# A change to a kernel

A Trainium2 kernel in Tile. Each change is traced through the code before it is run; then its result is given, and at the end why.

## The reference

~~~python
import numpy as np
import jax
import jax.numpy as jnp
def _softmax(x, axis=-1):
    return jax.nn.softmax(x, axis=axis)
def _gelu(x):
    return jax.nn.gelu(x, approximate=True)
def _silu(x):
    return jax.nn.silu(x)
def _sigmoid(x):
    return jax.nn.sigmoid(x)
def _layernorm(x, axis=-1, eps=1e-05):
    m = jnp.mean(x, axis=axis, keepdims=True)
    v = jnp.var(x, axis=axis, keepdims=True)
    return (x - m) / jnp.sqrt(v + eps)
def _scatter_add(tgt, idx, src, axis=0):
    return tgt.at[idx].add(src)
def _segment_sum(src, seg, n):
    return jax.ops.segment_sum(src, seg, n)
kernel_name = 'mk_adaln_d1_jaxref_r4_f00bca'
def setup_inputs(seed: int=0):
    np.random.seed(seed)
    _w = jnp.asarray
    def _L0_attn_setup():
        import jax, jax.numpy as jnp
        import numpy as np
        EPS = 1e-08
        def _combine(c1, c2):
            a1, b1 = c1
            a2, b2 = c2
            return (a1 * a2, a2 * b1 + b2)
        key = jax.random.key(seed)
        ks = jax.random.split(key, 5)
        B, S, D = (4, 512, 256)
        H = 2 * D
        x = jax.random.normal(ks[0], (B, S, D), dtype=jnp.float32)
        rms_scale = jnp.ones((D,), dtype=jnp.float32)
        split_scale = jax.random.uniform(ks[1], (D,), dtype=jnp.float32)
        W_K = jax.random.normal(ks[2], (D, H), dtype=jnp.float32) * D ** (-0.5)
        W_ugg = jax.random.normal(ks[3], (D, 3 * H), dtype=jnp.float32) * D ** (-0.5)
        W_out = jax.random.normal(ks[4], (H, D), dtype=jnp.float32) * H ** (-0.5)
        return {'x': x, 'rms_scale': rms_scale, 'split_scale': split_scale, 'W_K': W_K, 'W_ugg': W_ugg, 'W_out': W_out}
    _L0_attn_in = _L0_attn_setup()
    def _L0_ffn_setup():
        import jax, jax.numpy as jnp
        import numpy as np
        N_EMBED = 256
        FFN_HIDDEN = 1024
        NUM_EXPERTS = 8
        TOP_K = 2
        key = jax.random.key(seed)
        ks = jax.random.split(key, 8)
        d, f, E = (N_EMBED, FFN_HIDDEN, NUM_EXPERTS)
        s_d = 1.0 / np.sqrt(d)
        s_f = 1.0 / np.sqrt(f)
        return {'x': jax.random.normal(ks[0], (2, 512, d), dtype=jnp.float32), 'Wg': jax.random.uniform(ks[1], (d, E), jnp.float32, -s_d, s_d), 'bg': jax.random.uniform(ks[2], (E,), jnp.float32, -s_d, s_d), 'W1': jax.random.uniform(ks[3], (E, d, f), jnp.float32, -s_d, s_d), 'b1': jax.random.uniform(ks[4], (E, f), jnp.float32, -s_d, s_d), 'W2': jax.random.uniform(ks[5], (E, f, d), jnp.float32, -s_f, s_f), 'b2': jax.random.uniform(ks[6], (E, d), jnp.float32, -s_f, s_f)}
    _L0_ffn_in = _L0_ffn_setup()
    _L0_c = _w((lambda *s: np.random.randn(*s).astype(np.float32) * 0.05)(4, 256))
    _L0_wmod = _w((lambda *s: np.random.randn(*s).astype(np.float32) * 0.05)(256, 6 * 256) * 256 ** (-0.5))
    _d = {'L0_attn_x': _L0_attn_in['x'], 'L0_attn_rms_scale': _L0_attn_in['rms_scale'], 'L0_attn_split_scale': _L0_attn_in['split_scale'], 'L0_attn_W_K': _L0_attn_in['W_K'], 'L0_attn_W_ugg': _L0_attn_in['W_ugg'], 'L0_attn_W_out': _L0_attn_in['W_out'], 'L0_ffn_Wg': _L0_ffn_in['Wg'], 'L0_ffn_bg': _L0_ffn_in['bg'], 'L0_ffn_W1': _L0_ffn_in['W1'], 'L0_ffn_b1': _L0_ffn_in['b1'], 'L0_ffn_W2': _L0_ffn_in['W2'], 'L0_ffn_b2': _L0_ffn_in['b2'], 'L0_c': _L0_c, 'L0_wmod': _L0_wmod}
    _x0 = _d['L0_attn_x']
    _d['L0_attn_x'] = jax.random.normal(jax.random.fold_in(jax.random.key(seed), 1), (4, 1024, 256), dtype=_x0.dtype)
    del _x0
    return _d
def reference(L0_attn_x, L0_attn_rms_scale, L0_attn_split_scale, L0_attn_W_K, L0_attn_W_ugg, L0_attn_W_out, L0_ffn_Wg, L0_ffn_bg, L0_ffn_W1, L0_ffn_b1, L0_ffn_W2, L0_ffn_b2, L0_c, L0_wmod):
    def _L0_attn_ref(x, rms_scale, split_scale, W_K, W_ugg, W_out):
        import jax, jax.numpy as jnp
        import numpy as np
        EPS = 1e-08
        def _combine(c1, c2):
            a1, b1 = c1
            a2, b2 = c2
            return (a1 * a2, a2 * b1 + b2)
        B, S, D = x.shape
        residual = x
        norm = jnp.linalg.norm(x, axis=-1, keepdims=True) * D ** (-0.5)
        xn = rms_scale * x / (norm + EPS) * split_scale
        K = jax.nn.sigmoid(xn @ W_K)
        u, g_in, g_out = jnp.split(xn @ W_ugg, 3, axis=-1)
        u = u * jax.nn.sigmoid(g_in) * (1.0 - K)
        g_out = jax.nn.sigmoid(g_out)
        Kshift = jnp.concatenate([jnp.zeros_like(K[:, :1]), K[:, :-1]], axis=1)
        _, outputs = jax.lax.associative_scan(_combine, (Kshift, u), axis=1)
        y = outputs * g_out @ W_out
        return y + residual
    def _L0_ffn_ref(x, Wg, bg, W1, b1, W2, b2):
        import jax, jax.numpy as jnp
        import numpy as np
        N_EMBED = 256
        FFN_HIDDEN = 1024
        NUM_EXPERTS = 8
        TOP_K = 2
        gate_scores = jax.nn.softmax(x @ Wg + bg, axis=-1)
        topk_scores, topk_idx = jax.lax.top_k(gate_scores, TOP_K)
        topk_scores = topk_scores / (jnp.sum(topk_scores, axis=-1, keepdims=True) + 1e-08)
        onehot = jax.nn.one_hot(topk_idx, NUM_EXPERTS, dtype=x.dtype)
        combine_w = jnp.einsum('bsk,bske->bse', topk_scores, onehot)
        output = jnp.zeros_like(x)
        for e in range(NUM_EXPERTS):
            h = jax.nn.gelu(x @ W1[e] + b1[e])
            y = h @ W2[e] + b2[e]
            output = output + y * combine_w[..., e:e + 1]
        return output
    x = L0_attn_x
    mod = (_silu(L0_c) @ L0_wmod).reshape(L0_c.shape[0], 6, 1, -1)
    sa, ca, ga, sb, cb, gb = (mod[:, 0], mod[:, 1], mod[:, 2], mod[:, 3], mod[:, 4], mod[:, 5])
    ga = (2 * (ga >= 0) - 1) * jnp.maximum(jnp.abs(ga), 0.25)
    gb = (2 * (gb >= 0) - 1) * jnp.maximum(jnp.abs(gb), 0.25)
    h = _layernorm(x, axis=-1) * (1 + ca) + sa
    x = x + ga * _L0_attn_ref(h, L0_attn_rms_scale, L0_attn_split_scale, L0_attn_W_K, L0_attn_W_ugg, L0_attn_W_out)
    h = _layernorm(x, axis=-1) * (1 + cb) + sb
    x = x + gb * _L0_ffn_ref(h, L0_ffn_Wg, L0_ffn_bg, L0_ffn_W1, L0_ffn_b1, L0_ffn_W2, L0_ffn_b2)
    return x
_drawn_inputs = setup_inputs
def setup_inputs(seed=0):
    import zlib
    import numpy as np
    out = dict(_drawn_inputs(seed))
    spreads = {'L0_attn_rms_scale': (1.0, 0.6)}
    factors = {'L0_attn_split_scale': 4.433,
     'L0_attn_W_K': 8.0,
     'L0_ffn_bg': 8.0,
     'L0_ffn_b1': 25.42,
     'L0_ffn_b2': 8.0}
    for name, (base, spread) in spreads.items():
        noise = np.random.default_rng([zlib.crc32(name.encode()), seed]).standard_normal(out[name].shape)
        drawn = base * np.exp(spread * noise) if base else spread * noise
        out[name] = jnp.asarray(drawn.astype(out[name].dtype))
    for name, factor in factors.items():
        out[name] = (out[name] * factor).astype(out[name].dtype)
    return out
~~~

## The kernel

This version passes the check below. Parts that the changes do not touch are left out, as marked.

~~~python
from contextlib import ExitStack
import concourse.bass as bass
import concourse.tile as tile
from concourse import mybir
from concourse.bass import IndirectOffsetOnAxis, ds, ts
from concourse.masks import make_identity
from concourse._compat import with_exitstack
F32 = mybir.dt.float32
I32 = mybir.dt.int32
AF = mybir.ActivationFunctionType
ALU = mybir.AluOpType
AX = mybir.AxisListType
PSUM = bass.MemoryType.PSUM
# ... lines 14 to 33 left out
):
    nc = tc.nc
    P = 128
    B, S, D = x.shape
    H = W_out.shape[0]
    E, _, F = W1.shape
    T = B * S
    KC = D // P
    HC = H // P
    FC = F // P
    NT = S // P
    TB = 512
    NB = S // TB
    NCH = T // TB
    TPB = TB // P
    TK = 256
    HK = TK // P
    LN_EPS = 1e-5
    RMS_EPS = 1e-8
    TOPK_EPS = 1e-8
# ... lines 54 to 60 stand in the diff
    hx = dram.tile([T, 2 * D], F32, tag="hx", name="hx")
    n_places = E * T + TK
    lists = dram.tile([n_places, 2], I32, tag="lists", name="lists")
    rows = dram.tile([B, 6, D], F32, tag="rows", name="rows")
    b1d = dram.tile([E, P, FC], F32, tag="b1d", name="b1d")
    out_rows = out.rearrange("b s d -> (b s) d")
    const = ctx.enter_context(tc.tile_pool(name="const", bufs=1))
    apool = ctx.enter_context(tc.tile_pool(name="attn", bufs=1))
    deep = ctx.enter_context(tc.tile_pool(name="deep", bufs=2))
    work = ctx.enter_context(tc.tile_pool(name="work", bufs=3))
# ... lines 71 to 78 stand in the diff
            engines={
                mybir.EngineType.PE, mybir.EngineType.DVE,
                mybir.EngineType.Activation, mybir.EngineType.SP,
            }
        )
    )
# ... lines 85 to 93 stand in the diff
        X[c_] = {"x": xb}
    setup_ctx = ctx.enter_context(ExitStack())
    setup = setup_ctx.enter_context(tc.tile_pool(name="setup", bufs=1))
    c_sb = setup.tile([B, D], F32, tag="c", name="c_sb")
    wmod_sb = setup.tile([P, KC, 6 * D], F32, tag="wmod", name="wmod_sb")
    b1_sb = setup.tile([E * FC, P], F32, tag="b1", name="b1_sb")
    rms_sb = setup.tile([P, KC], F32, tag="rms", name="rms_sb")
    split_sb = setup.tile([P, KC], F32, tag="split", name="split_sb")
    rs_sb = const.tile([P, KC], F32, tag="rs", name="rs_sb")
    wg_sb = const.tile([P, KC, E], F32, tag="wg", name="wg_sb")
    bg_sb = const.tile([P, E], F32, tag="bg", name="bg_sb")
    wmod_r = wmod.rearrange("(k p) m -> p k m", p=P)
    wu_r = W_ugg.rearrange("(k p) h -> p k h", p=P)
# ... lines 107 to 124 stand in the diff
    nc.gpsimd.memset(ones, 1.0)
    before = const.tile([P, P], F32, tag="before", name="before")
    nc.gpsimd.affine_select(
        before, ones, [[1, P]], ALU.is_gt, 0.0, base=0, channel_multiplier=-1
    )
    rank_of = const.tile([P, NT, E], F32, tag="rank_of", name="rank_of")
    head = const.tile([P, E], F32, tag="head", name="head")
# ... lines 132 to 134 left out
    again = const.tile([P, E, NT], F32, tag="again", name="again")
    nc.gpsimd.memset(again, 1.0)
    nc.gpsimd.memset(again[:, :, 0:1], 0.0)
    count = const.tile([P, E], F32, tag="count", name="count")
    nc.gpsimd.memset(count, 0.0)
    token = const.tile([P, NT], F32, tag="token", name="token")
    nc.gpsimd.iota(
        token, [[P, NT]], base=0, channel_multiplier=1, allow_small_or_imprecise_dtypes=True
    )
    number = const.tile([P, NJ], F32, tag="number", name="number")
# ... lines 145 to 152 stand in the diff
    nc.gpsimd.iota(pre[:, :, 0], [[1, n_pre]], base=0, channel_multiplier=n_pre % P)
    expo = const.tile([P, 2, TPB], F32, tag="expo", name="expo")
    nc.gpsimd.memset(expo[:, 0, :], -0.5)
    nc.gpsimd.memset(expo[:, 1, :], 0.5)
    def clamp_gate(g, what: str):
        shape = [g.shape[0], D]
        size = setup.tile(shape, F32, tag="size", name=f"size{what}")
        sign = setup.tile(shape, F32, tag="sign", name=f"sign{what}")
        nc.vector.tensor_scalar(size, g, -1.0, 0.25, ALU.mult, ALU.max)
        nc.vector.tensor_max(size, size, g)
        nc.vector.tensor_scalar(sign, g, 0.0, 2.0, ALU.is_ge, ALU.mult)
# ... lines 164 to 180 stand in the diff
    scT = setup.tile([P, KC, B], F32, tag="scT", name="scT")
    pt = ps_tr.tile([P, TB], F32, tag="tr", name="pt_c")
    for k in range(KC):
        nc.tensor.transpose(pt[:, k * B : (k + 1) * B], sc[:, ts(k, P)], ident[:B, :B])
# ... lines 185 to 194 stand in the diff
        for k in range(KC):
            nc.tensor.matmul(
                pm[:, :w],
                lhsT=scB[:, k, :],
                rhs=wmod_sb[:, k, ds(i * TB, w)],
                start=(k == 0),
                stop=(k == KC - 1),
# ... lines 202 to 236 stand in the diff
        nc.vector.tensor_copy(b1T.rearrange("p e c -> p (e c)"), pb[:, : E * FC])
# ... lines 238 to 248 stand in the diff
            nc.scalar.dma_start(
# ... lines 250 to 291 stand in the diff
            for t in range(TPB):
                nc.tensor.transpose(pt[:, ts(t, P)], src[:, t, ts(k, P)], ident)
            if scales:
                nc.scalar.activation(dst[:, k, :], pt, AF.Copy, scale=rs_sb[:, k : k + 1])
            else:
                nc.scalar.copy(dst[:, k, :], pt)
    def a_turn(c_):
# ... lines 299 to 313 stand in the diff
                    ps,
                    lhsT=w[:, k, col : col + P],
                    rhs=hT[:, k, :],
# ... lines 317 to 353 stand in the diff
            X[c_]["py"].append(py)
            for t in range(2):
# ... lines 356 to 377 stand in the diff
            )
# ... lines 379 to 397 stand in the diff
        hT = deep.tile([P, KC, TB], F32, tag="hT2", name=f"hT2_{c_}", bufs=1)
        X[c_]["hT2"] = hT
        transposes(X[c_]["h2"], hT, f"f{c_}", False)
    sh = [P, NT, E]
    def wide(v):
        return v.unsqueeze(2).broadcast_to((P, NT, E))
    def over(v):
        return v.unsqueeze(1).broadcast_to((P, NT, E))
    R = {}
    def f_gate(c_):
        b, i = divmod(c_, NB)
        if i == 0:
            R[b] = {"p": small.tile(sh, F32, tag="p", name=f"p_{b}")}
        hT = X[c_]["hT2"]
        pl = ps_tr.tile([P, TPB, E], F32, tag="tr", name=f"pl_{c_}")
        for n in range(TPB):
            for k in range(KC):
                nc.tensor.matmul(
                    pl[:, n, :],
                    lhsT=hT[:, k, ts(n, P)],
                    rhs=wg_sb[:, k, :],
                    start=(k == 0),
                    stop=(k == KC - 1),
                )
        nc.vector.tensor_add(
# ... lines 423 to 429 stand in the diff
            in_=what,
            in_offset=None,
            bounds_check=E * T - 1,
            oob_is_err=False,
        )
        for other in scattered[kind]:
            tc.declare_no_dep(ins.ins, other.ins, reason="other places")
        if kind == "in" and not scattered[kind]:
            wait_for(ins, scattered["out"])
        scattered[kind].append(ins)
    def r_softmax(b):
        p = R[b]["p"]
# ... lines 442 to 453 stand in the diff
        key = small.tile(sh, F32, tag="key", name=f"key_{b}")
        top = small.tile([P, NT], F32, tag="top", name=f"top_{b}")
        for r in range(2):
            src = p if r == 0 else rest
            nc.vector.tensor_reduce(best[r], src, AX.X, ALU.max)
            nc.vector.tensor_tensor(key, src, wide(best[r]), ALU.is_equal)
            nc.vector.tensor_mul(key, key, rank_of)
            nc.vector.tensor_reduce(top, key, AX.X, ALU.max)
            nc.vector.tensor_tensor(pick[r], key, wide(top), ALU.is_equal)
            if r == 0:
                nc.vector.scalar_tensor_tensor(rest, pick[0], -2.0, p, ALU.mult, ALU.add)
        R[b].update(pick=pick, best=best, key=key)
        chose = small.tile(sh, F32, tag="chose", name=f"chose_{b}")
        nc.vector.tensor_add(chose, pick[0], pick[1])
        upto = small.tile([P, E, NT], F32, tag="upto", name=f"upto_{b}")
        by_e = small.tile([P, E, NT], F32, tag="by_e", name=f"by_e_{b}")
# ... lines 470 to 482 left out
        R[b].update(chose=chose, earlier=earlier, ended=ended)
# ... lines 484 to 492 left out
    def r_rank_pe(b):
        chose = R[b]["chose"]
        pr = ps_tr.tile([P, NT + 1, E], F32, tag="tr", name=f"pr_{b}")
        flat = pr[:, :NT, :].rearrange("p n e -> p (n e)")
        nc.tensor.matmul(
            flat, lhsT=before, rhs=chose.rearrange("p n e -> p (n e)"), start=True, stop=False
        )
        nc.tensor.matmul(
            flat, lhsT=ones, rhs=R[b]["earlier"].rearrange("p n e -> p (n e)"),
            start=False, stop=True,
        )
        nc.tensor.matmul(pr[:, NT, :], lhsT=ones, rhs=R[b]["ended"], start=True, stop=True)
        R[b]["pr"] = pr
    def r_place(b):
# ... lines 507 to 510 left out
        if b == 0:
# ... lines 512 to 514 left out
            at = small.tile(shn, F32, tag="at", name="at", bufs=1)
# ... lines 516 to 536 left out
        for r in range(2):
            place = small.tile([P, NT], F32, tag=f"place{r}", name=f"place{r}_{b}")
# ... lines 539 to 544 left out
    def blocks_of(shift: float):
        what = f"{int(shift)}"
# ... lines 547 to 556 left out
    def table(cum, step, lead, n, what):
        tab = small.tile([P, 2, n], I32, tag=f"tab{what}", name=f"tab{what}", bufs=1)
        past = small.tile([P, n, E], F32, tag="past", name=f"past{what}", bufs=1)
        who = small.tile([P, n], F32, tag="who", name=f"who{what}", bufs=1)
        at = small.tile([P, n], F32, tag="atb", name=f"atb{what}", bufs=1)
# ... lines 562 to 580 left out
    def early_table():
        nb = blocks_of(0.0)
        cum = up_to(nb, "e")
        tab = table(cum, nb, None, NE, "e")
        left = small.tile([P, E], F32, tag="left", name="left", bufs=1)
        nc.vector.tensor_sub(left, nb, cum)
        nc.vector.tensor_scalar(left, left, float(NE), 0.0, ALU.add, ALU.max)
        nc.vector.tensor_tensor(done[:, :E], left, nb, ALU.min)
        return tab
    def late_table():
        nb = blocks_of(float(TK - 1))
        nc.vector.tensor_sub(nb, nb, done[:, :E])
        cum = up_to(nb, "l")
        step = small.tile([P, E], F32, tag="step", name="step", bufs=1)
        nc.vector.tensor_sub(step, done[:, :E], done[:, 1:])
        nc.vector.tensor_add(step, step, nb)
        return table(cum, step, done[:, 0:1], NJ - NE, "l")
# ... lines 598 to 601 left out
    BK = {}
    pools = {}
    def seen(j: int):
        return EARLY_B * S if j < NE else T
    def fetch(j: int, tab, i: int):
# ... lines 607 to 611 left out
        at = nc.values_load(
# ... lines 613 to 616 left out
        with nc.allow_non_contiguous_dma(reason="pairs of a list"):
            ld = nc.sync.dma_start(out=ent, in_=by_block[at])
        hb, gathers = [], []
# ... lines 620 to 637 left out
        BK[j] = dict(ent=ent, hb=hb, w1=w1, w2=w2, bb=bb, b2b=b2b, ld=ld, gathers=gathers, acc=[])
    def wait_for(ins, others):
        for other in others:
            tc.add_manual_dep(
                ins.ins, other.ins.name,
                mybir.DependencyInfo(mybir.DependencyClass.Sync, mybir.DependencyReason.DATA),
                reason="all of it is there",
            )
    def b_turn(j: int):
        hb = BK[j]["hb"]
        pt = ps_tr.tile([P, KC, TK], F32, tag="tr", name=f"ptx_{j}")
        for k in range(KC):
            for t in range(HK):
                nc.tensor.transpose(pt[:, k, ts(t, P)], hb[t][:, ts(k, P)], ident)
        xT = xpool.tile([P, KC, TK], F32, tag="xT", name=f"xT_{j}")
        nc.vector.tensor_copy(xT, pt)
        BK[j]["xT"] = xT
    def b_up(j: int):
        w1, bb, xT = (BK[j][n] for n in ("w1", "bb", "xT"))
        g = xpool.tile([P, FC, TK], F32, tag="g", name=f"g_{j}", bufs=1)
        BK[j]["g"] = g
        for f2 in range(FC // 2):
            ph = ps_mm.tile([P, 2, TK], F32, tag="mm", name=f"ph_{j}_{f2}")
            for u in range(2):
                fc = 2 * f2 + u
                for k in range(KC):
                    nc.tensor.matmul(
                        ph[:, u, :],
                        lhsT=w1[:, k, ts(fc, P)],
                        rhs=xT[:, k, :],
# ... lines 668 to 673 stand in the diff
    def b_down(j: int):
        g, w2, b2b, ent, hb = (BK[j][n] for n in ("g", "w2", "b2b", "ent", "hb"))
        for t in range(HK):
            py = ps_y.tile([P, D], F32, tag="y", name=f"pye_{j}_{t}")
            for fc in range(FC):
                nc.tensor.matmul(
                    py,
                    lhsT=g[:, fc, ts(t, P)],
                    rhs=w2[:, fc, :],
                    start=(fc == 0),
                    stop=(fc == FC - 1),
                )
            yb = xpool.tile([P, D], F32, tag="yb", name=f"yb_{j}_{t}", bufs=4)
            nc.vector.tensor_add(yb, py, b2b)
            nc.vector.scalar_tensor_tensor(
                yb, yb, ent[:, t, 1:2].bitcast(F32), hb[t][:, D:], ALU.mult, ALU.mult
            )
            BK[j]["acc"].append(
                nc.gpsimd.indirect_dma_start(
                    out=out_rows[: seen(j)],
                    out_offset=IndirectOffsetOnAxis(ap=ent[:, t, 0:1], axis=0),
                    in_=yb, in_offset=None, bounds_check=seen(j) - 1, oob_is_err=True,
# ... lines 696 to 809 stand in the diff
        b_down(j)
# ... lines 811 to 817 stand in the diff
    "L0_attn_W_out", "L0_ffn_Wg", "L0_ffn_bg", "L0_ffn_W1", "L0_ffn_b1", "L0_ffn_W2", "L0_ffn_b2",
    "L0_c", "L0_wmod",
]
_OUTS = [((4, 1024, 256), "float32")]
def kernel(**inputs):
# ... lines 823 to 829 left out
    for name in _INS:
        a = _np.ascontiguousarray(inputs[name])
        arrays[f"in_{name}_dram"] = a
        args.append(nc.dram_tensor(f"in_{name}_dram", a.shape, _mybir.dt.from_np(a.dtype), kind="ExternalInput").ap())
    for i, (shape, dtype) in enumerate(_OUTS):
        dt = _mybir.dt.from_np(_np.dtype(dtype))
        args.append(nc.dram_tensor(f"out_{i}_dram", shape, dt, kind="ExternalOutput").ap())
# ... lines 837 to 839 left out
    got = tuple(r.results[0][f"out_{i}_dram"] for i in range(len(_OUTS)))
    return got[0]
~~~

## The check

Each version is built for the chip and then run in the instruction-level simulator with its race detector on. The run must end, and the outputs must be finite and agree with the reference within bounds. A version can fail by a data race, a semaphore race, a deadlock, NaN or inf, wrong values, a read of memory that it has not written, or a refusal by the build. The simulator fills memory that was never written with NaN and refuses most reads of bytes that still belong to an earlier tile. Tile gives a tile its slot at its first write; tiles of one tag take their slots in the order in which the code first writes them, while other ready work may be reordered; a deadlock over slots is found when the kernel is built.

## Change 1, to the kernel above

~~~diff
--- before.py
+++ after.py
@@ -54,7 +54,7 @@
     FAR = float(1 << 20)
     NJ = (2 * T + E * (TK - 1)) // TK
     BPE = T // TK
-    NE = 6
+    NE = 8
     EARLY_B = 2
     assert NE <= (2 * EARLY_B * S - E * (TK - 1)) // TK
     dram = ctx.enter_context(tc.tile_pool(name="dram", bufs=1, space=bass.MemoryType.DRAM))
@@ -71,8 +71,8 @@
     small = ctx.enter_context(tc.tile_pool(name="small", bufs=2))
     xpool = ctx.enter_context(tc.tile_pool(name="blocks", bufs=2))
     ps_tr = ctx.enter_context(tc.tile_pool(name="ps_tr", bufs=2, space=PSUM))
-    ps_mm = ctx.enter_context(tc.tile_pool(name="ps_mm", bufs=3, space=PSUM))
-    ps_y = ctx.enter_context(tc.tile_pool(name="ps_y", bufs=3, space=PSUM))
+    ps_mm = ctx.enter_context(tc.tile_pool(name="ps_mm", bufs=4, space=PSUM))
+    ps_y = ctx.enter_context(tc.tile_pool(name="ps_y", bufs=2, space=PSUM))
     order = ctx.enter_context(ExitStack())
     order.enter_context(
         tc.manual_schedule(
@@ -85,9 +85,14 @@
     wk_sb = apool.tile([P, KC, H], F32, tag="wk", name="wk_sb")
     wu_sb = apool.tile([P, KC, 3 * H], F32, tag="wu", name="wu_sb")
     wo_sb = apool.tile([P, HC, D], F32, tag="wo", name="wo_sb")
+    kts = [
+        [apool.tile([P, TB + 1], F32, tag=f"kt{i}{hc}", name=f"kt{i}{hc}") for hc in range(HC)]
+        for i in range(NB)
+    ]
+    ends = [apool.tile([P, TB], F32, tag=f"s{hc}", name=f"s{hc}") for hc in range(HC)]
     X = {}
     def load_x(c_: int, eng):
-        xb = deep.tile([P, TPB, D], F32, tag="x", name=f"x_{c_}", bufs=4)
+        xb = deep.tile([P, TPB, D], F32, tag="x", name=f"x_{c_}", bufs=5)
         b, i = divmod(c_, NB)
         src = x[b].rearrange("(n p) d -> p n d", p=P)
         eng.dma_start(out=xb, in_=src[:, ts(i, TPB), :])
@@ -107,18 +112,13 @@
     nc.sync.dma_start(out=c_sb, in_=c)
     load_x(0, nc.scalar)
     nc.sync.dma_start(out=wmod_sb[:, :, : 2 * D], in_=wmod_r[:, :, : 2 * D])
-    with nc.allow_non_contiguous_dma(reason="a few hundred elements, once"):
-        nc.scalar.dma_start(out=rms_sb, in_=rms_scale.rearrange("(k p) -> p k", p=P))
-        nc.scalar.dma_start(out=split_sb, in_=split_scale.rearrange("(k p) -> p k", p=P))
+    nc.sync.dma_start(out=wmod_sb[:, :, 2 * D :], in_=wmod_r[:, :, 2 * D :])
     nc.sync.dma_start(out=wk_sb, in_=W_K.rearrange("(k p) h -> p k h", p=P))
     for g in (1, 0, 2):
         nc.sync.dma_start(out=wu_sb[:, :, ts(g, H)], in_=wu_r[:, :, ts(g, H)])
-    nc.sync.dma_start(out=wmod_sb[:, :, 2 * D :], in_=wmod_r[:, :, 2 * D :])
+    load_x(1, nc.sync)
     nc.sync.dma_start(out=wo_sb, in_=W_out.rearrange("(c p) d -> p c d", p=P))
-    load_x(1, nc.sync)
-    nc.scalar.dma_start(out=b1_sb, in_=b1.rearrange("e (c p) -> (e c) p", p=P))
-    nc.scalar.dma_start(out=wg_sb, in_=Wg.rearrange("(k p) e -> p k e", p=P))
-    nc.scalar.dma_start(out=bg_sb, in_=bg.rearrange("(o e) -> o e", o=1).broadcast_to((P, E)))
+    load_x(2, nc.sync)
     ident = const.tile([P, P], F32, tag="ident", name="ident")
     make_identity(nc, ident)
     ones = const.tile([P, P], F32, tag="ones", name="ones")
@@ -145,8 +145,8 @@
     nc.gpsimd.iota(
         number, [[1, NJ]], base=0, channel_multiplier=0, allow_small_or_imprecise_dtypes=True
     )
-    edge = const.tile([P, HC], F32, tag="edge", name="edge")
-    carry = const.tile([P, HC], F32, tag="carry", name="carry")
+    for hc in range(HC):
+        nc.gpsimd.memset(kts[0][hc][:, 0:1], 0.0)
     n_pre = n_places // P
     pre = setup.tile([P, n_pre, 2], I32, tag="pre", name="pre")
     nc.gpsimd.memset(pre, 0)
@@ -164,17 +164,23 @@
         nc.vector.scalar_tensor_tensor(g, sign, -1.0, size, ALU.add, ALU.mult)
     def stats(xb, what: str):
         st = small.tile([P, TPB, 6], F32, tag="st", name=f"st_{what}")
-        mv = small.tile([P, TPB, 2], F32, tag="mv", name=f"mv_{what}")
-        rstd = small.tile([P, TPB], F32, tag="rstd", name=f"rstd_{what}")
-        nmr = small.tile([P, TPB], F32, tag="nmr", name=f"nmr_{what}")
+        mv = small.tile([P, TPB, 2], F32, tag="mv", name=f"mv_{what}", bufs=4)
+        rstd = small.tile([P, TPB], F32, tag="rstd", name=f"rstd_{what}", bufs=4)
         for n in range(TPB):
             nc.vector.bn_stats(st[:, n, :], xb[:, n, :])
         for n in range(TPB):
             nc.vector.bn_aggr(mv[:, n, :], st[:, n, :])
         nc.vector.tensor_scalar_add(rstd, mv[:, :, 1], LN_EPS)
         nc.gpsimd.tensor_tensor(rstd, rstd, expo[:, 0, :], ALU.pow)
-        nc.vector.scalar_tensor_tensor(nmr, mv[:, :, 0], -1.0, rstd, ALU.mult, ALU.mult)
-        return rstd, nmr
+        return mv, rstd
+    def modulated(dst, xb, st, scale, shift, n):
+        mv, rstd = st
+        nc.vector.scalar_tensor_tensor(
+            dst[:, n, :], xb[:, n, :], mv[:, n, 0:1], scale, ALU.subtract, ALU.mult
+        )
+        nc.vector.scalar_tensor_tensor(
+            dst[:, n, :], dst[:, n, :], rstd[:, n : n + 1], shift, ALU.mult, ALU.add
+        )
     sc = setup.tile([B, D], F32, tag="sc", name="sc")
     nc.scalar.activation(sc, c_sb, AF.Sigmoid)
     nc.vector.tensor_mul(sc, sc, c_sb)
@@ -185,10 +191,9 @@
     nc.vector.tensor_copy(scT.rearrange("p k b -> p (k b)"), pt[:, : KC * B])
     scB = setup.tile([P, KC, P], F32, tag="scB", name="scB")
     nc.vector.tensor_copy(scB, scT[:, :, 0:1].broadcast_to((P, KC, P)))
-    md0 = deep.tile([P, 5, D], F32, tag="md", name="md_0")
+    mda = deep.tile([P, 2, D], F32, tag="mda", name="mda_0")
+    mdf = deep.tile([P, 3, D], F32, tag="mdf", name="mdf_0")
     X[0]["stats"] = stats(X[0]["x"], "a0")
-    nc.vector.tensor_mul(rs_sb, rms_sb, split_sb)
-    nc.vector.tensor_single_scalar(pre[:, :, 0], pre[:, :, 0], P - 1, ALU.bitwise_and)
     def first_rows(i: int):
         w = min(TB, 5 * D - i * TB)
         pm = ps_mm.tile([P, TB], F32, tag="mm", name=f"pm0_{i}")
@@ -202,35 +207,39 @@
             )
         return pm
     pm = first_rows(0)
-    nc.vector.tensor_scalar_add(md0[:, 1, :], pm[:, D:], 1.0)
-    nc.scalar.copy(md0[:, 0, :], pm[:, :D])
+    nc.vector.tensor_scalar_add(mda[:, 1, :], pm[:, D:], 1.0)
+    nc.scalar.copy(mda[:, 0, :], pm[:, :D])
+    pm = first_rows(1)
+    nc.scalar.copy(mdf[:, 0:2, :].rearrange("p r d -> p (r d)"), pm)
+    pm = first_rows(2)
+    nc.scalar.activation(mdf[:, 2, :], pm[:, :D], AF.Identity, bias=ones[:, 0:1])
+    rows_sb = setup.tile([B, 6, D], F32, tag="rows_sb", name="rows_sb")
+    for i in range(6 * D // TB):
+        pm = ps_mm.tile([P, TB], F32, tag="mm", name=f"pm_{i}")
+        for k in range(KC):
+            nc.tensor.matmul(
+                pm[:B, :],
+                lhsT=scT[:, k, :],
+                rhs=wmod_sb[:, k, ts(i, TB)],
+                start=(k == 0),
+                stop=(k == KC - 1),
+            )
+        nc.scalar.copy(rows_sb[:, 2 * i : 2 * i + 2, :].rearrange("b r d -> b (r d)"), pm[:B, :])
+    with nc.allow_non_contiguous_dma(reason="a few hundred elements, once"):
+        nc.scalar.dma_start(out=rms_sb, in_=rms_scale.rearrange("(k p) -> p k", p=P))
+        nc.scalar.dma_start(out=split_sb, in_=split_scale.rearrange("(k p) -> p k", p=P))
+    def other_loads():
+        nc.scalar.dma_start(out=b1_sb, in_=b1.rearrange("e (c p) -> (e c) p", p=P))
+        nc.scalar.dma_start(out=wg_sb, in_=Wg.rearrange("(k p) e -> p k e", p=P))
+        nc.scalar.dma_start(out=bg_sb, in_=bg.rearrange("(o e) -> o e", o=1).broadcast_to((P, E)))
     def other_rows():
-        for i in (1, 2):
-            pm = first_rows(i)
-            nc.vector.tensor_copy(md0[:, 2 * i, :], pm[:, :D])
-            if i == 1:
-                nc.vector.tensor_copy(md0[:, 3, :], pm[:, D:])
-        nc.vector.tensor_scalar_add(md0[:, 4, :], md0[:, 4, :], 1.0)
-        clamp_gate(md0[:, 2, :], "0")
-        rows_sb = setup.tile([B, 6, D], F32, tag="rows_sb", name="rows_sb")
-        for i in range(6 * D // TB):
-            pm = ps_mm.tile([P, TB], F32, tag="mm", name=f"pm_{i}")
-            for k in range(KC):
-                nc.tensor.matmul(
-                    pm[:B, :],
-                    lhsT=scT[:, k, :],
-                    rhs=wmod_sb[:, k, ts(i, TB)],
-                    start=(k == 0),
-                    stop=(k == KC - 1),
-                )
-            nc.vector.tensor_copy(
-                rows_sb[:, 2 * i : 2 * i + 2, :].rearrange("b r d -> b (r d)"), pm[:B, :]
-            )
+        clamp_gate(mdf[:, 0, :], "0")
         for j in (1, 4):
             nc.vector.tensor_scalar_add(rows_sb[:, j, :], rows_sb[:, j, :], 1.0)
         for j in (2, 5):
             clamp_gate(rows_sb[:, j, :], f"r{j}")
         nc.sync.dma_start(out=rows, in_=rows_sb)
+        nc.vector.tensor_single_scalar(pre[:, :, 0], pre[:, :, 0], P - 1, ALU.bitwise_and)
         b1T = setup.tile([P, E, FC], F32, tag="b1T", name="b1T")
         pb = ps_tr.tile([P, TB], F32, tag="tr", name="pt_b1")
         nc.tensor.transpose(pb[:, : E * FC], b1_sb, ident[: E * FC, : E * FC])
@@ -238,11 +247,15 @@
         nc.scalar.dma_start(out=lists.rearrange("(p r) c -> p r c", p=P), in_=pre)
         with nc.allow_non_contiguous_dma(reason="rows of 32 bytes, once"):
             nc.scalar.dma_start(out=b1d.rearrange("e p c -> p e c"), in_=b1T)
-    MD = {0: md0}
-    def load_md(b: int):
-        md = deep.tile([P, 5, D], F32, tag="md", name=f"md_{b}")
-        nc.sync.dma_start(out=md, in_=rows[b : b + 1, :5, :].broadcast_to((P, 5, D)))
-        MD[b] = md
+    MDA, MDF = {0: mda}, {0: mdf}
+    def load_mda(b: int):
+        if b < B:
+            MDA[b] = deep.tile([P, 2, D], F32, tag="mda", name=f"mda_{b}")
+            nc.sync.dma_start(out=MDA[b], in_=rows[b : b + 1, :2, :].broadcast_to((P, 2, D)))
+    def load_mdf(b: int):
+        if b < B:
+            MDF[b] = deep.tile([P, 3, D], F32, tag="mdf", name=f"mdf_{b}")
+            nc.sync.dma_start(out=MDF[b], in_=rows[b : b + 1, 2:5, :].broadcast_to((P, 3, D)))
     hx_stores, hx_gates, x1_stores = [], [], []
     def store_gb(b: int):
         hx_gates.append(
@@ -250,42 +263,45 @@
                 out=hx[ts(b, S), D:], in_=rows[b, 5:6, :].broadcast_to((S, D))
             )
         )
-    def wide_row(md, j):
-        return md[:, j, :].unsqueeze(1).broadcast_to((P, TPB, D))
-    def norm(dst, xb, st):
-        rstd, nmr = st
-        for n in range(TPB):
-            nc.scalar.activation(
-                dst[:, n, :], xb[:, n, :], AF.Identity,
-                bias=nmr[:, n : n + 1], scale=rstd[:, n : n + 1],
-            )
+    def wide_row(row):
+        return row.unsqueeze(1).broadcast_to((P, TPB, D))
+    WO = {}
+    def scale_out(b: int):
+        WO[b] = deep.tile([P, HC, D], F32, tag="wob", name=f"wo_{b}", bufs=1)
+        nc.vector.tensor_mul(
+            WO[b], wo_sb, MDF[b][:, 0, :].unsqueeze(1).broadcast_to((P, HC, D))
+        )
     def a_stats(c_):
         X[c_]["stats"] = stats(X[c_]["x"], f"a{c_}")
-    def a_norm(c_):
-        h = deep.tile([P, TPB, D], F32, tag="h", name=f"h_{c_}", bufs=3)
-        X[c_]["h"] = h
-        norm(h, X[c_]["x"], X[c_]["stats"])
     def a_mod(c_):
-        h, md = X[c_]["h"], MD[c_ // NB]
-        nc.vector.tensor_mul(h, h, wide_row(md, 1))
-        nc.gpsimd.tensor_add(h, h, wide_row(md, 0))
+        h = deep.tile([P, TPB, D], F32, tag="h", name=f"h_{c_}")
+        u = work.tile([P, TPB, D], F32, tag="u", name=f"u_{c_}", bufs=1)
+        X[c_].update(h=h, u=u)
+        md = MDA[c_ // NB]
+        for n in range(TPB):
+            modulated(h, X[c_]["x"], X[c_]["stats"], md[:, 1, :], md[:, 0, :], n)
     def a_square(c_):
-        h = X[c_]["h"]
+        h, u = X[c_]["h"], X[c_]["u"]
         ss = small.tile([P, TPB], F32, tag="ss", name=f"ss_{c_}")
         X[c_]["ss"] = ss
         for n in range(TPB):
-            sq = work.tile([P, D], F32, tag="sq", name=f"sq_{c_}_{n}", bufs=2)
-            nc.scalar.activation(sq, h[:, n, :], AF.Square, accum_out=ss[:, n : n + 1])
-    def a_scale(c_):
-        h, ss = X[c_]["h"], X[c_]["ss"]
+            nc.scalar.activation(
+                u[:, n, :], h[:, n, :], AF.Square, accum_out=ss[:, n : n + 1]
+            )
+    def a_root(c_):
+        ss = X[c_]["ss"]
         nc.vector.tensor_scalar(ss, ss, 1.0 / D, 1e-30, ALU.mult, ALU.max)
         nc.gpsimd.tensor_tensor(ss, ss, expo[:, 1, :], ALU.pow)
+    def a_scale(c_):
+        h, ss, u = X[c_]["h"], X[c_]["ss"], X[c_]["u"]
         nc.vector.tensor_scalar_add(ss, ss, RMS_EPS)
         nc.vector.reciprocal(ss, ss)
-        u = work.tile([P, TPB, D], F32, tag="u", name=f"u_{c_}", bufs=1)
-        X[c_]["u"] = u
         for n in range(TPB):
             nc.vector.tensor_scalar_mul(u[:, n, :], h[:, n, :], ss[:, n : n + 1])
+    def a_skip(c_):
+        h, xb = X[c_]["h"], X[c_]["x"]
+        nc.gpsimd.tensor_mul(h, h, wide_row(MDF[c_ // NB][:, 0, :]))
+        nc.gpsimd.tensor_add(xb, xb, h)
     def transposes(src, dst, what, scales):
         for k in range(KC):
             pt = ps_tr.tile([P, TB], F32, tag="tr", name=f"pt{what}_{k}")
@@ -299,15 +315,16 @@
         hT = deep.tile([P, KC, TB], F32, tag="hT", name=f"hT_{c_}")
         X[c_]["hT"] = hT
         transposes(X[c_]["u"], hT, f"a{c_}", True)
-    def project_pe(c_, hc):
+    def project(c_, hc, mid=()):
         hT = X[c_]["hT"]
-        if hc == 0:
-            X[c_]["z"] = deep.tile([P, HC, TB], F32, tag="z", name=f"z_{c_}")
-        got = {}
-        for w, col, what in (
-            (wk_sb, hc * P, "k"), (wu_sb, H + hc * P, "gi"),
-            (wu_sb, hc * P, "u"), (wu_sb, 2 * H + hc * P, "go"),
-        ):
+        part = c_ % NB
+        X[c_].setdefault("z", [])
+        z = work.tile([P, TB], F32, tag="z", name=f"z_{c_}_{hc}", bufs=6)
+        X[c_]["z"].append(z)
+        kt = kts[part][hc]
+        nu = work.tile([P, TB], F32, tag="nu", name=f"nu_{c_}_{hc}", bufs=2)
+        go = work.tile([P, TB], F32, tag="go", name=f"go_{c_}_{hc}", bufs=2)
+        def product(w, col, what):
             ps = ps_mm.tile([P, TB], F32, tag="mm", name=f"p{what}_{c_}_{hc}")
             for k in range(KC):
                 nc.tensor.matmul(
@@ -317,37 +334,26 @@
                     start=(k == 0),
                     stop=(k == KC - 1),
                 )
-            got[what] = ps
-            if what == "k":
-                kt = work.tile([P, TB + 1], F32, tag="kt", name=f"kt_{c_}_{hc}")
-                got["kt"] = kt
-                if c_ % NB == 0:
-                    nc.gpsimd.memset(kt[:, 0:1], 0.0)
-                else:
-                    nc.gpsimd.tensor_copy(kt[:, 0:1], edge[:, hc : hc + 1])
-                nc.scalar.activation(kt[:, 1:], ps, AF.Sigmoid)
-                if c_ % NB < NB - 1:
-                    nc.gpsimd.tensor_copy(edge[:, hc : hc + 1], kt[:, TB:])
-            elif what == "gi":
-                nu = work.tile([P, TB], F32, tag="nu", name=f"nu_{c_}_{hc}")
-                got["nu"] = nu
-                nc.scalar.activation(nu, ps, AF.Sigmoid)
-            elif what == "u":
-                nc.vector.tensor_mul(got["nu"], got["nu"], ps)
-            else:
-                go = work.tile([P, TB], F32, tag="go", name=f"go_{c_}_{hc}", bufs=2)
-                got["go"] = go
-                nc.scalar.activation(go, ps, AF.Sigmoid)
-        kt, nu, go = got["kt"], got["nu"], got["go"]
-        sc_t = work.tile([P, TB], F32, tag="s", name=f"s_{c_}_{hc}", bufs=2)
+            return ps
+        ps = product(wk_sb, hc * P, "k")
+        nc.scalar.activation(kt[:, 1:], ps, AF.Sigmoid)
+        if part < NB - 1:
+            nc.scalar.activation(kts[part + 1][hc][:, 0:1], ps[:, TB - 1 :], AF.Sigmoid)
+        nc.scalar.activation(nu, product(wu_sb, H + hc * P, "gi"), AF.Sigmoid)
+        for step in mid:
+            step()
+        nc.vector.tensor_mul(nu, nu, product(wu_sb, hc * P, "u"))
+        nc.scalar.activation(go, product(wu_sb, 2 * H + hc * P, "go"), AF.Sigmoid)
         nc.vector.scalar_tensor_tensor(nu, kt[:, 1:], 1.0, nu, ALU.subtract, ALU.mult)
-        first = 0.0 if c_ % NB == 0 else carry[:, hc : hc + 1]
-        nc.vector.tensor_tensor_scan(sc_t, kt[:, :TB], nu, first, ALU.mult, ALU.subtract)
-        if c_ % NB < NB - 1:
-            nc.gpsimd.tensor_copy(carry[:, hc : hc + 1], sc_t[:, TB - 1 :])
-        nc.vector.tensor_mul(X[c_]["z"][:, hc, :], sc_t, go)
+        if part < NB - 1:
+            s_ = ends[hc]
+        else:
+            s_ = work.tile([P, TB], F32, tag="s", name=f"s_{c_}_{hc}", bufs=2)
+        first = 0.0 if part == 0 else ends[hc][:, TB - 1 :]
+        nc.vector.tensor_tensor_scan(s_, kt[:, :TB], nu, first, ALU.mult, ALU.subtract)
+        nc.vector.tensor_mul(z, s_, go)
     def o_pe(c_):
-        z = X[c_]["z"]
+        z, wo = X[c_]["z"], WO[c_ // NB]
         X[c_]["py"] = []
         for q in range(TPB // 2):
             py = ps_y.tile([P, 2, D], F32, tag="y", name=f"pya_{c_}_{q}")
@@ -356,22 +362,17 @@
                 for hc in range(HC):
                     nc.tensor.matmul(
                         py[:, t, :],
-                        lhsT=z[:, hc, ts(2 * q + t, P)],
-                        rhs=wo_sb[:, hc, :],
+                        lhsT=z[hc][:, ts(2 * q + t, P)],
+                        rhs=wo[:, hc, :],
                         start=(hc == 0),
                         stop=(hc == HC - 1),
                     )
     def o_resid(c_):
-        h, xb, md = X[c_]["h"], X[c_]["x"], MD[c_ // NB]
+        xb = X[c_]["x"]
         b, i = divmod(c_, NB)
-        ga = md[:, 2, :].unsqueeze(1).broadcast_to((P, 2, D))
-        last = c_ == NCH - 1
         for q in range(TPB // 2):
             at = ds(2 * q, 2)
-            hr, xr = h[:, at, :], xb[:, at, :]
-            nc.vector.tensor_add(hr, hr, X[c_]["py"][q])
-            (nc.vector if last else nc.gpsimd).tensor_mul(hr, hr, ga)
-            nc.gpsimd.tensor_add(xr, xr, hr)
+            nc.vector.tensor_add(xb[:, at, :], xb[:, at, :], X[c_]["py"][q])
         x1_stores.append(
             nc.sync.dma_start(
                 out=out[b].rearrange("(n p) d -> p n d", p=P)[:, ts(i, TPB), :], in_=xb
@@ -379,19 +380,35 @@
         )
     def f_stats(c_):
         X[c_]["stats"] = stats(X[c_]["x"], f"f{c_}")
+    def f_shift(c_):
+        mv, rstd = X[c_]["stats"]
+        nmr = small.tile([P, TPB], F32, tag="nmr", name=f"nmr_{c_}")
+        X[c_]["nmr"] = nmr
+        nc.vector.scalar_tensor_tensor(nmr, mv[:, :, 0], -1.0, rstd, ALU.mult, ALU.mult)
     def f_norm(c_):
-        h = deep.tile([P, TPB, D], F32, tag="h2", name=f"h2_{c_}")
-        X[c_]["h2"] = h
-        norm(h, X[c_]["x"], X[c_]["stats"])
+        h, xb, nmr, (_, rstd) = new_h2(c_), X[c_]["x"], X[c_]["nmr"], X[c_]["stats"]
+        for n in range(TPB):
+            nc.scalar.activation(
+                h[:, n, :], xb[:, n, :], AF.Identity,
+                bias=nmr[:, n : n + 1], scale=rstd[:, n : n + 1],
+            )
+    def new_h2(c_):
+        X[c_]["h2"] = deep.tile([P, TPB, D], F32, tag="h2", name=f"h2_{c_}")
+        return X[c_]["h2"]
     def f_mod(c_):
-        h, md = X[c_]["h2"], MD[c_ // NB]
+        h, md = X[c_]["h2"], MDF[c_ // NB]
+        nc.vector.tensor_mul(h, h, wide_row(md[:, 2, :]))
+        nc.gpsimd.tensor_add(h, h, wide_row(md[:, 1, :]))
+    def f_mod_alone(c_):
+        h, md = new_h2(c_), MDF[c_ // NB]
+        for n in range(TPB):
+            modulated(h, X[c_]["x"], X[c_]["stats"], md[:, 2, :], md[:, 1, :], n)
+    def f_store(c_):
         b, i = divmod(c_, NB)
-        nc.vector.tensor_mul(h, h, wide_row(md, 4))
-        nc.gpsimd.tensor_add(h, h, wide_row(md, 3))
         hx_stores.append(
             nc.sync.dma_start(
                 out=hx[ts(b, S), :D].rearrange("(n p) d -> p n d", p=P)[:, ts(i, TPB), :],
-                in_=h,
+                in_=X[c_]["h2"],
             )
         )
     def f_turn(c_):
@@ -423,7 +440,13 @@
             R[b]["p"][:, ts(i, TPB), :], pl, bg_sb.unsqueeze(1).broadcast_to((P, TPB, E))
         )
     scattered = {"out": [], "in": []}
+    waiting = []
     def scatter(place, what, kind):
+        waiting.append((place, what, kind))
+    def drain(n: int):
+        for _ in range(min(n, len(waiting))):
+            scatter_now(*waiting.pop(0))
+    def scatter_now(place, what, kind):
         ins = nc.gpsimd.indirect_dma_start(
             out=lists[:, :],
             out_offset=IndirectOffsetOnAxis(ap=place, axis=0),
@@ -442,12 +465,14 @@
         m = small.tile([P, NT], F32, tag="m", name=f"m_{b}")
         nc.vector.tensor_reduce(m, p, AX.X, ALU.max)
         nc.vector.tensor_sub(p, p, wide(m))
-        nc.scalar.activation(p, p, AF.Exp)
+    def r_exp(b):
+        nc.scalar.activation(R[b]["p"], R[b]["p"], AF.Exp)
+    def r_pick(b):
+        p = R[b]["p"]
+        m = small.tile([P, NT], F32, tag="m", name=f"m2_{b}")
         nc.vector.tensor_reduce(m, p, AX.X, ALU.add)
         nc.vector.reciprocal(m, m)
         nc.vector.tensor_mul(p, p, wide(m))
-    def r_pick(b):
-        p = R[b]["p"]
         pick = [small.tile(sh, F32, tag=f"pick{r}", name=f"pick{r}_{b}") for r in range(2)]
         best = [small.tile([P, NT], F32, tag=f"best{r}", name=f"best{r}_{b}") for r in range(2)]
         rest = small.tile(sh, F32, tag="rest", name=f"rest_{b}")
@@ -668,6 +693,8 @@
                         start=(k == 0),
                         stop=(k == KC - 1),
                     )
+            for u in range(2):
+                fc = 2 * f2 + u
                 nc.scalar.activation(
                     g[:, fc, :], ph[:, u, :], AF.Gelu_apprx_tanh, bias=bb[:, fc : fc + 1]
                 )
@@ -696,114 +723,140 @@
                     compute_op=ALU.add,
                 )
             )
-    a_norm(0)
     a_mod(0)
     a_square(0)
+    a_root(0)
+    a_stats(1)
+    nc.vector.tensor_mul(rs_sb, rms_sb, split_sb)
     a_scale(0)
     a_turn(0)
     tab = {}
     for c_ in range(NCH):
-        nxt, prv = c_ + 1, c_ - 1
-        more, was = nxt < NCH, prv >= 0
-        b = c_ // NB
-        if c_ + 2 < NCH:
-            load_x(c_ + 2, nc.sync)
+        nxt, prv, old = c_ + 1, c_ - 1, c_ - 2
+        more, was, been = nxt < NCH, prv >= 0, old >= 0
+        b, part = divmod(c_, NB)
+        route = old // NB if been and old % NB == NB - 1 else None
+        placed = (c_ - 3) // NB if c_ >= 3 and (c_ - 3) % NB == NB - 1 else None
+        if c_ + 3 < NCH:
+            load_x(c_ + 3, nc.sync)
         if more:
-            a_stats(nxt)
-        project_pe(c_, 0)
-        if c_ == 0:
-            other_rows()
-            load_md(1)
-            setup_ctx.close()
-            pools["w"] = ctx.enter_context(tc.tile_pool(name="weights", bufs=2))
-        if more:
-            a_norm(nxt)
-        if c_ >= 2:
-            f_gate(c_ - 2)
+            a_mod(nxt)
+        if placed is not None:
+            r_place(placed)
+        project(c_, 0, [lambda: a_square(nxt)] if more else [])
+        drain(4)
+        a_skip(c_)
         if was:
             o_pe(prv)
             o_resid(prv)
+        if been:
+            f_turn(old)
+        if part == NB - 1:
+            load_mdf(b + 1)
+        if c_ == 0:
+            other_loads()
+            other_rows()
+        if part == 0:
+            scale_out(b)
         if more:
-            a_mod(nxt)
-        route = c_ >= 3 and c_ % NB == NB - 1
-        if route:
-            r_softmax((c_ - 2) // NB)
-        project_pe(c_, 1)
+            a_root(nxt)
         if was:
             f_stats(prv)
-            f_norm(prv)
-        if more:
-            a_square(nxt)
+        if placed == EARLY_B - 1:
+            tab["e"] = early_table()
+        project(c_, 1)
+        drain(4)
+        if been:
+            f_gate(old)
+        if part == 0:
+            if c_ == 0:
+                setup_ctx.close()
+                pools["w"] = ctx.enter_context(tc.tile_pool(name="weights", bufs=2))
+            load_mda(b + 1)
+            if c_ == 0:
+                load_mdf(1)
         if more:
             a_scale(nxt)
+        else:
+            fetch(0, tab["e"], 0)
+            wait_for(BK[0]["ld"], scattered["out"] + scattered["in"])
+            fetch(1, tab["e"], 1)
         if was:
-            f_mod(prv)
-        if route:
-            r_pick((c_ - 2) // NB)
-        if not more:
-            fetch(0, tab["e"], 0)
-            fetch(1, tab["e"], 1)
-            wait_for(BK[0]["ld"], scattered["out"] + scattered["in"])
-        project_pe(c_, 2)
+            f_shift(prv)
+        if route is not None:
+            r_softmax(route)
+        project(
+            c_, 2,
+            ([lambda: f_norm(prv)] if was else [])
+            + ([lambda: r_exp(route)] if route is not None else []),
+        )
+        drain(4)
         if more:
             a_turn(nxt)
         else:
             b_turn(0)
-        if c_ % NB == NB - 1 and b + 2 < B:
-            load_md(b + 2)
-        if c_ % NB == 0:
+        if part == 0:
             store_gb(b)
-        project_pe(c_, 3)
+        if c_ + 2 < NCH:
+            a_stats(c_ + 2)
         if was:
-            f_turn(prv)
-        if route:
-            rb = (c_ - 2) // NB
-            r_rank_pe(rb)
-            r_place(rb)
-            if rb == EARLY_B - 1:
-                tab["e"] = early_table()
+            f_mod(prv)
+            f_store(prv)
+        if route is not None:
+            r_pick(route)
+        project(c_, 3)
+        drain(4)
+        if route is not None:
+            r_rank_pe(route)
     last = NCH - 1
-    f_gate(last - 1)
+    drain(len(waiting))
+    f_turn(last - 1)
     b_up(0)
     b_turn(1)
+    r_place(B - 2)
+    o_pe(last)
+    f_gate(last - 1)
+    o_resid(last)
+    f_stats(last)
     b_down(0)
     fetch(2, tab["e"], 2)
-    o_pe(last)
-    o_resid(last)
-    f_stats(last)
+    drain(4)
+    f_mod_alone(last)
+    f_store(last)
     b_up(1)
-    f_norm(last)
+    f_turn(last)
     b_turn(2)
-    f_mod(last)
     b_down(1)
     fetch(3, tab["e"], 3)
-    f_turn(last)
+    drain(6)
+    f_gate(last)
+    r_softmax(B - 1)
     b_up(2)
-    f_gate(last)
+    r_exp(B - 1)
     b_turn(3)
-    r_softmax(B - 1)
+    drain(6)
+    r_pick(B - 1)
+    r_rank_pe(B - 1)
     b_down(2)
-    fetch(4, tab["e"], 4)
-    r_pick(B - 1)
-    b_up(3)
-    r_rank_pe(B - 1)
-    fetch(5, tab["e"], 5)
-    r_place(B - 1)
-    tab["l"] = late_table()
-    b_turn(4)
-    b_down(3)
+    for j in range(4, NE):
+        fetch(j, tab["e"], j)
+        if j == 4:
+            r_place(B - 1)
+        elif j == 5:
+            tab["l"] = late_table()
+        b_up(j - 1)
+        b_turn(j)
+        drain(8)
+        b_down(j - 1)
+    drain(len(waiting))
     def late(j: int):
         if j < NJ:
             fetch(j, tab["l"], j - NE)
-    late(6)
-    wait_for(BK[6]["ld"], scattered["in"])
-    for ins in BK[6]["gathers"]:
+    late(NE)
+    wait_for(BK[NE]["ld"], scattered["in"])
+    for ins in BK[NE]["gathers"]:
         wait_for(ins, hx_stores + hx_gates)
-    b_up(4)
-    b_turn(5)
-    b_down(4)
-    late(7)
-    for j in range(5, NJ):
+    for j in range(NE - 1, NJ):
         b_up(j)
         if j + 1 < NJ:
             b_turn(j + 1)
@@ -811,7 +864,7 @@
         if j == NE:
             for ins in BK[j]["acc"]:
                 wait_for(ins, x1_stores)
-        late(j + 3)
+        late(j + 2)
     order.close()
 _INS = [
     "L0_attn_x", "L0_attn_rms_scale", "L0_attn_split_scale", "L0_attn_W_K", "L0_attn_W_ugg",
~~~

### Trace

1. Hunks in diff order.
- `NE` goes 6→8. PSUM pools: `ps_mm` 3→4, `ps_y` 3→2.
- New apool tags `kt{i}{hc}` (8 × 2052 B) and `s{hc}` (4 × 2048 B); `x` bufs 4→5.
- Load order on the SP and Activation queues changes; `edge`/`carry` are replaced by a memset of column 0 of `kts[0]`.
- `stats` returns `(mv, rstd)` with 4 bufs; `modulated` is new. `md` splits into `mda` (rows 0,1) and `mdf` (rows 2,3,4).
- Setup rows move early. `other_rows` now holds `clamp_gate(mdf[:, 0, :], "0")`.
- `scale_out` (tag `wob`, bufs 1), `a_skip` and `a_root` are new. `project` has `mid` steps, z has 6 bufs, and `o_resid` only adds.
- `f_shift`, `f_mod_alone`, `f_store`, queued scatters with `drain`, `r_exp`.
- The gelu loop is split off, and the main loop and tail are reordered.

2. `NE`. The assertion reads `NE <= (2 * EARLY_B * S - E * (TK - 1)) // TK` = (4096 − 2040)//256 = 2056//256 = 8, so 8 is admitted. PSUM is 2 + 4 + 2 = 8 banks of 2 KiB, which equals the eight the Trainium skill's PSUM page gives. `o_pe` opens two `y` tiles and `o_resid` empties both afterwards, so two bufs suffice.

3. Scan state. Is column 0 of `kts[1][hc]` written before the scan reads it? At part 0, `nc.scalar.activation(kts[part + 1][hc][:, 0:1], ps[:, TB - 1 :], AF.Sigmoid)` writes it. At part 1, `kt[:, 1:]` writes the other 512 columns, and the scan reads `kt[:, :TB]`. `kts[0]` column 0 stays zero across batches, since `kt[:, 1:]` avoids it. `ends[hc][:, TB - 1 :]` comes from part 0's scan and is read in part 1 before the next batch rewrites it. These carries are right.

4. Slots by hand.
- x: in trip c, `load_x(c_ + 3)` leaves c−1 to c+3 live, five tiles; x_(c−2) was last read by `f_norm` in trip c−1.
- z: `project(c_, 0)` makes a fifth live z, then `o_pe(prv)` frees four, so six suffice.
- h: h_(c−1) ended with `a_skip(c−1)`, so h_(c+1) has a slot beside h_c.
- u: `a_turn(c_)` in trip c−1 ends the old u before `a_square(nxt)` writes the new one.

5. `mdf` loads. Trip 0 calls `load_mdf(1)`, and trip 1 calls `load_mdf(b + 1)` = `load_mdf(1)` again. Does the third tile wait for `mdf_0`, whose `f_mod(1)` stands in trip 2 after `scale_out(1)`? The first `mdf_1` has no reader before `MDF[1]` is replaced, so its own slot is released once its DMA has landed. Slots come from a free pool, so the second load can take that one. Redundant, with no cycle on that account.

6. `pr` held across trips. `r_rank_pe(2)` ends trip 7, and `r_place(B - 2)` follows `f_turn(last - 1)`, `b_up(0)` and `b_turn(1)`. One of the two `ps_tr` slots is held meanwhile; the transposes pass through the other, freed in turn by Activation copies and DVE. No reader of those depends on `r_place(2)`, so they proceed serially.

7. Gate values for chunk 0. Who writes row 0 of `mdf_0`, and in which form, before each reader? After `first_rows(1)`, `nc.scalar.copy(mdf[:, 0:2, :].rearrange("p r d -> p (r d)"), pm)` puts the raw `ga` there. The clamp is only in `other_rows`: `clamp_gate(mdf[:, 0, :], "0")`, which ends by writing g in place with `(g, sign, -1.0, size, ALU.add, ALU.mult)`. Trip c_ = 0 runs in this order: `a_mod(1)`, `project(0, 0, ...)`, `drain(4)`, `a_skip(c_)`, then `other_loads()`, `other_rows()`, then `scale_out(0)`. So `a_skip(0)` executes `nc.gpsimd.tensor_mul(h, h, wide_row(MDF[c_ // NB][:, 0, :]))` on the raw row, before the clamp is traced.

8. Could the schedule put the clamp first? Dependencies follow the traced order: `a_skip(0)` reads the row and `clamp_gate` writes it later, a write-after-read that holds the clamp back. The raw value is read on every schedule. No race arises, because that order is enforced.

9. Size. `c` is about 0.05, so silu(c) is about 0.025; `wmod` entries are about 0.05/16 ≈ 0.003; the sum over 256 is about 0.025 × 0.003 × 16 ≈ 0.0013. The reference uses magnitude at least 0.25. Chunk 0, batch 0 rows 0 to 511, therefore gets x + 0.001·h in place of x ± 0.25·h, while `scale_out(0)`, after the clamp, scales the other term rightly. With h near unit spread, about 0.25 per element is missing over one eighth of the output. The second layernorm and the expert choice of those tokens then start from a wrong x too.

10. Other readers of clamped rows. `a_skip(1)` in trip 1 sees the clamped row. Batches 1 to 3 load from `rows`, stored after `clamp_gate(rows_sb[:, j, :], f"r{j}")` for 2 and 5. Row 4's plus one comes from `bias=ones[:, 0:1]` for batch 0 and from the (1, 4) loop for the others. Only chunk 0 is hit.

11. Routing order. c=3 routes 0, c=4 places 0, c=5 routes 1, c=6 places 1 and builds the early table, c=7 routes 2. The early fetch at c=7 follows four drains of 4 in c=6 and two in c=7. The tail drains 4 + 6 + 6 = 16 between `r_place(2)` and `r_place(3)`, and 8 + 8 afterwards, with `drain(len(waiting))` before the late wait. How many scatters a place makes is left out; 16 would fit everywhere. `late(NE)` then `late(j + 2)` from j = 7 fetches 8, 9, 10 and on without a gap.

12. Space. The visible net growth is some 14 KiB; the total cannot be formed, since several pools' tiles are left out.

13. Weighing. Certain on every schedule is the unclamped gate in `a_skip(0)`: finite but wrong values in chunk 0. Space, the repeated `mdf_1` load and the held `pr` bank remain possibilities with no printed line that makes them fail. The forecast is that the build and run end, and the comparison with the reference fails.

Verdict before the run: it gives wrong values (chance of passing: 5 in 100).

### Result

The version gave wrong values.

~~~text
output 0 (4, 1024, 256): relative error 8.392e-02 (under 2e-2 is asked for); farthest at (0, 79, 186): 4.128145694732666 for 5.196595668792725
~~~

## Trying a fix

Steps 7 to 9 found it. Relative error 8.392e-02 against 2e-2, with the farthest element (0, 79, 186) in batch 0, chunk 0, fits `a_skip(0)` reading raw `ga`. Clamping straight after the copy into `mdf` serves both `a_skip(0)` and `scale_out(0)`.

~~~diff
--- before.py
+++ after.py
@@ -212,4 +212,5 @@
     pm = first_rows(1)
     nc.scalar.copy(mdf[:, 0:2, :].rearrange("p r d -> p (r d)"), pm)
+    clamp_gate(mdf[:, 0, :], "0")
     pm = first_rows(2)
     nc.scalar.activation(mdf[:, 2, :], pm[:, :D], AF.Identity, bias=ones[:, 0:1])
@@ -234,5 +235,4 @@
         nc.scalar.dma_start(out=bg_sb, in_=bg.rearrange("(o e) -> o e", o=1).broadcast_to((P, E)))
     def other_rows():
-        clamp_gate(mdf[:, 0, :], "0")
         for j in (1, 4):
             nc.vector.tensor_scalar_add(rows_sb[:, j, :], rows_sb[:, j, :], 1.0)
~~~

The clamp is now traced before trip 0, so `a_skip(0)` and `scale_out(0)` both read the same clamped row. It uses the same `setup` tags `size` and `sign`, still before `setup_ctx.close()`, so no space is added. The vector engine waits only for a copy that depends on setup matmuls, so no cycle arises. The failing version already ran to its end; a second numeric fault hidden under the first is the remaining risk. Chance of passing: 94 in 100.

The patched version passed the check.

The run confirms that the clamp's late place was the fault and that space, the repeated load and the held bank pass the check; the patched version was not run on a chip. The patch cures the fault. The clamp now also stands ahead of `a_mod(0)` on the vector engine, behind a copy that needs the second `wmod_sb` load. Placed after `a_turn(0)`, before the loop, it would avoid that order.

## Why change 1 failed

Tile keeps dependencies in the traced order, so a read traced ahead of an in-place write gets the unfinished value without any race. Before the change the gate was first read in `o_resid(0)`, in trip 1, after `other_rows()` in trip 0, and that order protected it.

On a chip. It would compute the same wrong values, since the instruction order itself is wrong; not run.

The trace in hindsight. The forecast was right, and for the right cause: steps 7, 8 and 9 decide the case and hold.

One false count, step 11: "8 + 8 afterwards". `for j in range(4, NE)` with `NE` 8 makes four trips, each with `drain(8)`, so 32 follow `r_place(B - 1)`.

Steps 11 and 12 rested on left-out lines for the scatter count and the space total. The patched version keeps the repeated `load_mdf(1)`, the held `pr` bank and the same space, so its pass settles those doubts for the build and the simulator.

To carry over. When a change moves the use of a value to an earlier phase, as the gate moved from `o_resid` to `a_skip`, check on the first trip that every in-place step finishing that value is written before the new first read, above all where the first batch is prepared by hand.
